# A change to a kernel

A Trainium2 kernel in Tile. Each change is traced through the code before it is run; then its result is given, and at the end why.

## The inputs

From the reference program:

~~~python
kernel_name = 'mk_sandwich_d1_jaxref_r4_72d827'
_drawn_inputs = setup_inputs
def setup_inputs(seed: int=0):
    np.random.seed(seed)
    _w = jnp.asarray
    def _L0_attn_setup():
        import jax, jax.numpy as jnp
        import numpy as np
        D_MODEL = 256
        NUM_HEADS = 16
        D_H = D_MODEL // NUM_HEADS
        BATCH, SEQ = (4, 512)
        key = jax.random.key(seed)
        kx, kq, kk, kv, ko = jax.random.split(key, 5)
        sigma = (2.0 / (D_MODEL + D_MODEL)) ** 0.5
        def trunc(k):
            return jax.random.truncated_normal(k, -3.0, 3.0, (D_MODEL, D_MODEL), dtype=jnp.float32) * sigma
        return {'x': jax.random.normal(kx, (BATCH, SEQ, D_MODEL), dtype=jnp.float32), 'Wq': trunc(kq), 'Wk': trunc(kk), 'Wv': trunc(kv), 'Wo': trunc(ko)}
    _L0_attn_in = _L0_attn_setup()
    def _L0_ffn_setup():
        import jax, jax.numpy as jnp
        import numpy as np
        ALPHA = 1.702
        LIMIT = 7.0
        TOP_K = 2
        key = jax.random.key(seed)
        ks = jax.random.split(key, 4)
        B, S, H, E, I = (2, 256, 256, 8, 512)
        return {'hidden_states': jax.random.normal(ks[0], (B, S, H), jnp.float32), 'router_weight': jax.random.normal(ks[1], (E, H), jnp.float32), 'router_bias': jnp.zeros((E,), jnp.float32), 'gate_up_proj': jax.random.normal(ks[2], (E, H, 2 * I), jnp.float32) * 0.02, 'gate_up_bias': jnp.zeros((E, 2 * I), jnp.float32), 'down_proj': jax.random.normal(ks[3], (E, I, H), jnp.float32) * 0.02, 'down_bias': jnp.zeros((E, H), jnp.float32)}
    _L0_ffn_in = _L0_ffn_setup()
    _d = {'L0_attn_x': _L0_attn_in['x'], 'L0_attn_Wq': _L0_attn_in['Wq'], 'L0_attn_Wk': _L0_attn_in['Wk'], 'L0_attn_Wv': _L0_attn_in['Wv'], 'L0_attn_Wo': _L0_attn_in['Wo'], 'L0_ffn_router_weight': _L0_ffn_in['router_weight'], 'L0_ffn_router_bias': _L0_ffn_in['router_bias'], 'L0_ffn_gate_up_proj': _L0_ffn_in['gate_up_proj'], 'L0_ffn_gate_up_bias': _L0_ffn_in['gate_up_bias'], 'L0_ffn_down_proj': _L0_ffn_in['down_proj'], 'L0_ffn_down_bias': _L0_ffn_in['down_bias']}
    _x0 = _d['L0_attn_x']
    _d['L0_attn_x'] = jax.random.normal(jax.random.fold_in(jax.random.key(seed), 1), (8, 1024, 256), dtype=_x0.dtype)
    del _x0
    return _d
def setup_inputs(seed=0):
    import zlib
    import numpy as np
    out = dict(_drawn_inputs(seed))
    spreads = {'L0_ffn_router_bias': (0.0, 0.486),
     'L0_ffn_gate_up_bias': (0.0, 0.1),
     'L0_ffn_down_bias': (0.0, 0.1)}
    factors = {}
    for name, (base, spread) in spreads.items():
        noise = np.random.default_rng([zlib.crc32(name.encode()), seed]).standard_normal(out[name].shape)
        drawn = base * np.exp(spread * noise) if base else spread * noise
        out[name] = jnp.asarray(drawn.astype(out[name].dtype))
    for name, factor in factors.items():
        out[name] = (out[name] * factor).astype(out[name].dtype)
    return out
~~~

## The kernel

This version passes the check below. Parts that the changes do not touch are left out, as marked.

~~~python
# ... lines 1 to 4 stand in the diff
from concourse import mybir
from concourse.bass import ds, ts
from concourse.masks import make_identity
from concourse._compat import with_exitstack
F32 = mybir.dt.float32
AF = mybir.ActivationFunctionType
ALU = mybir.AluOpType
AX = mybir.AxisListType
PSUM = bass.MemoryType.PSUM
P = 128
EPS = 1e-5
NEG = -3.0e38
ALPHA = 1.702
LIMIT = 7.0
def lockstep(*gens):
    live = list(gens)
    while live:
        for g in list(live):
            if next(g, "end") == "end":
                live.remove(g)
@with_exitstack
def attn_moe_kernel(
    ctx: ExitStack,
    tc: tile.TileContext,
    x: bass.AP,
    wq: bass.AP,
    wk: bass.AP,
    wv: bass.AP,
    wo: bass.AP,
    router_w: bass.AP,
    router_b: bass.AP,
    gate_up: bass.AP,
    gate_up_b: bass.AP,
    down: bass.AP,
    down_b: bass.AP,
    out: bass.AP,
):
    nc = tc.nc
    B, S, D = x.shape
# ... lines 44 to 50 stand in the diff
    NC = S // QC
    E = router_w.shape[0]
    FF = down.shape[1]
    FT = FF // P
    TB = 512
    NT = B * S // TB
    NTB = TB // P
    EA = 2
    const = ctx.enter_context(tc.tile_pool(name="const", bufs=1))
    small = ctx.enter_context(tc.tile_pool(name="small", bufs=4))
    dram = ctx.enter_context(tc.tile_pool(name="dram", bufs=1, space=bass.MemoryType.DRAM))
    x1_dram = [
        dram.tile([P, NTB, D], F32, tag=f"x1d{t}", name=f"x1d{t}") for t in range(NT)
    ]
    x_t = x.rearrange("b (t n p) d -> (b t) p n d", p=P, n=NTB)
    out_t = out.rearrange("b (t n p) d -> (b t) p n d", p=P, n=NTB)
    ident = const.tile([P, P], F32, name="ident")
    make_identity(nc, ident)
    nhalf = const.tile([P, NTB], F32, name="nhalf")
# ... lines 70 to 96 stand in the diff
    nc.gpsimd.affine_select(
        out=lower, in_=lower, compare_op=ALU.is_gt, fill=0.0,
        base=0, pattern=[[1, E], [-1, E]], channel_multiplier=0,
    )
    upper = const.tile([P, E, E], F32, name="upper")
    nc.gpsimd.memset(upper, 1.0)
    nc.gpsimd.affine_select(
# ... lines 104 to 134 stand in the diff
                ps = wps.tile([P, KT, P], F32, tag="wps")
# ... lines 136 to 164 stand in the diff
        for kt in range(KT):
            nc.tensor.transpose(ps[:, kt, :], rwr[:, ts(kt, P)], ident[:E, :E])
        nc.vector.tensor_copy(rwT, ps)
        gubr = wp.tile([E * 2 * FT, P], F32, tag="gubr")
        nc.sync.dma_start(out=gubr, in_=gate_up_b.rearrange("e (c p) -> (e c) p", p=P))
        ps = wps.tile([P, E * 2 * FT], F32, tag="wps")
        nc.tensor.transpose(ps, gubr, ident[: E * 2 * FT, : E * 2 * FT])
        nc.vector.tensor_copy(gub.rearrange("p e c -> p (e c)"), ps)
        nc.vector.tensor_scalar(gub[:, :, FT:], gub[:, :, FT:], 1.0, None, ALU.add)
        for n in range(NTB):
            nc.sync.dma_start(out=rbias[:, n, :], in_=router_b.partition_broadcast(P))
        nc.sync.dma_start(out=dnb, in_=down_b)
    def load_expert(e, wg, wd, i):
        nc.sync.dma_start(
            out=wg[:, i], in_=gate_up[e].rearrange("(t p) f -> p t f", p=P)
        )
        nc.sync.dma_start(out=wd[:, i], in_=down[e].rearrange("(t p) d -> p t d", p=P))
    def ln_stats(src, nb):
        st = small.tile([P, NTB, 6], F32, tag="st", name="st")
        mv = small.tile([P, NTB, 2], F32, tag="mv", name="mv")
        for n in range(nb):
            nc.vector.bn_stats(st[:, n, :], src[:, n, :])
            nc.vector.bn_aggr(mv[:, n, :], st[:, n, :])
        ve = small.tile([P, NTB], F32, tag="ve", name="ve")
        nc.vector.tensor_scalar(
            ve[:, :nb], mv[:, :nb, 1:2].rearrange("p n c -> p (n c)"), EPS, None, ALU.add
        )
        rstd = small.tile([P, NTB], F32, tag="rstd", name="rstd")
        nc.gpsimd.tensor_tensor(rstd[:, :nb], ve[:, :nb], nhalf[:, :nb], ALU.pow)
        return mv, rstd
    def ln_apply(dst, src, mv, rstd, n):
        nc.vector.tensor_scalar(
            dst, src, mv[:, n, 0:1], rstd[:, n : n + 1], ALU.subtract, ALU.mult
        )
# ... lines 199 to 219 stand in the diff
                xn = ap2.tile([P, NTB, D], F32, tag="xn", name=f"xn_{b}_{t}")
                for n in range(NTB):
                    ln_apply(xn[:, n, :], xt[:, t * NTB + n, :], mv, rstd, n)
                yield
                for kt in range(KT):
# ... lines 225 to 399 stand in the diff
    ps_gu = ctx.enter_context(tc.tile_pool(name="ps_gu", bufs=2, space=PSUM))
    ps_dn = ctx.enter_context(tc.tile_pool(name="ps_dn", bufs=2, space=PSUM))
    ps_x = ctx.enter_context(tc.tile_pool(name="ps_x", bufs=2, space=PSUM))
    def load_x1(t):
        x1 = m3.tile([P, NTB, D], F32, tag="x1", name=f"x1_{t}")
        nc.sync.dma_start(out=x1, in_=x1_dram[t])
        return x1
    x1s = {0: load_x1(0)}
    experts = [(wguA[:, e], wdnA[:, e]) for e in range(EA)]
    for e in range(EA, E):
        wg = wB.tile([P, 1, KT, 2 * FF], F32, name=f"wgu{e}")
        wd = wB.tile([P, 1, FT, D], F32, name=f"wdn{e}")
        load_expert(e, wg, wd, 0)
        experts.append((wg[:, 0], wd[:, 0]))
    def route(t, x1, res):
        mv, rstd = ln_stats(x1, NTB)
        xn = m2.tile([P, NTB, D], F32, tag="xn2", name=f"xn2_{t}")
        for n in range(NTB):
            ln_apply(xn[:, n, :], x1[:, n, :], mv, rstd, n)
        xT = m2.tile([P, KT, TB], F32, tag="xT", name=f"xT_{t}")
        for kt in range(KT):
            ps = ps_x.tile([P, NTB, P], F32, tag="x", name=f"x2ps_{t}_{kt}")
            for n in range(NTB):
                nc.tensor.transpose(ps[:, n, :], xn[:, n, ts(kt, P)], ident)
            nc.scalar.copy(xT[:, kt, :], ps.rearrange("p n c -> p (n c)"))
        yield
        lps = ps_x.tile([P, NTB, E], F32, tag="x", name=f"lps_{t}")
        for n in range(NTB):
            for kt in range(KT):
                nc.tensor.matmul(
                    lps[:, n, :], lhsT=xT[:, kt, ts(n, P)], rhs=rwT[:, kt, :],
                    start=(kt == 0), stop=(kt == KT - 1),
                )
        lg = m2.tile([P, NTB, E], F32, tag="lg", name=f"lg_{t}")
        nc.vector.tensor_tensor(lg, lps, rbias, ALU.add)
        mx = small.tile([P, NTB], F32, tag="lmx", name="lmx")
        nc.vector.tensor_reduce(mx, lg, AX.X, ALU.max)
        nc.vector.tensor_tensor(
            lg, lg, mx.unsqueeze(2).to_broadcast([P, NTB, E]), ALU.subtract
        )
        sc = m2.tile([P, NTB, E], F32, tag="sc", name=f"sc_{t}")
        nc.gpsimd.tensor_tensor(
            sc.rearrange("p n e -> p (n e)"), euler, lg.rearrange("p n e -> p (n e)"), ALU.pow
        )
        yield
        sm = small.tile([P, NTB], F32, tag="lsm", name="lsm")
        nc.vector.tensor_reduce(sm, sc, AX.X, ALU.add)
        nc.vector.reciprocal(sm, sm)
        nc.vector.tensor_tensor(
            sc, sc, sm.unsqueeze(2).to_broadcast([P, NTB, E]), ALU.mult
        )
        rank = m2.tile([P, NTB, E], F32, tag="rank", name=f"rank_{t}")
        for n in range(NTB):
            s_j = sc[:, n, :].unsqueeze(1).to_broadcast([P, E, E])
            s_e = sc[:, n, :].unsqueeze(2).to_broadcast([P, E, E])
            gt = small.tile([P, E, E], F32, tag="gt", name="gt")
            ge = small.tile([P, E, E], F32, tag="ge", name="ge")
            nc.vector.tensor_tensor(gt, s_j, s_e, ALU.is_gt)
            nc.vector.tensor_tensor(ge, s_j, s_e, ALU.is_ge)
            nc.vector.tensor_tensor(gt, gt, upper, ALU.mult)
            nc.vector.tensor_tensor(ge, ge, lower, ALU.mult)
            nc.vector.tensor_tensor(ge, ge, gt, ALU.add)
            nc.vector.tensor_reduce(rank[:, n, :], ge, AX.X, ALU.add)
        w = m2.tile([P, NTB, E], F32, tag="w", name=f"w_{t}")
        nc.vector.scalar_tensor_tensor(w, rank, 2.0, sc, ALU.is_lt, ALU.mult)
        yield
        wps = ps_x.tile([E, NTB, P], F32, tag="x", name=f"wps_{t}")
        for n in range(NTB):
            nc.tensor.transpose(wps[:, n, :], w[:, n, :], ident)
        wT = m2.tile([E, NTB, P], F32, tag="wT", name=f"wT_{t}")
        nc.scalar.copy(wT, wps)
        acc = m2.tile([P, NTB, D], F32, tag="acc", name=f"acc_{t}")
        for n2 in range(NTB // 2):
            bps = ps_x.tile([P, 2, D], F32, tag="x", name=f"bps_{t}_{n2}")
            for k in range(2):
                nc.tensor.matmul(
                    bps[:, k, :], lhsT=wT[:, n2 * 2 + k, :], rhs=dnb, start=True, stop=True
                )
            nc.scalar.copy(acc[:, ts(n2, 2), :], bps)
        res[t] = (xT, w, acc)
        yield
    def hidden(t, e, xT, act):
        wg = experts[e][0]
        for f in range(FT):
            ps = ps_gu.tile([P, 2, TB], F32, tag="gu", name=f"gu_{t}_{e}_{f}")
            for half in range(2):
                for kt in range(KT):
                    nc.tensor.matmul(
                        ps[:, half, :],
                        lhsT=wg[:, kt, ds(half * FF + f * P, P)],
                        rhs=xT[:, kt, :],
                        start=(kt == 0), stop=(kt == KT - 1),
                    )
            gt = m3.tile([P, TB], F32, tag="gate", name=f"gate_{t}_{e}_{f}")
            nc.vector.tensor_scalar(
                gt, ps[:, 0, :], gub[:, e, f : f + 1], LIMIT, ALU.add, ALU.min
            )
            sg = m3.tile([P, TB], F32, tag="sig", name=f"sig_{t}_{e}_{f}")
            nc.scalar.activation(sg, gt, AF.Sigmoid, scale=ALPHA)
            up = m3.tile([P, TB], F32, tag="up", name=f"up_{t}_{e}_{f}")
            nc.vector.tensor_scalar(
                up, ps[:, 1, :], gub[:, e, FT + f : FT + f + 1], LIMIT + 1.0, ALU.add, ALU.min
            )
            nc.gpsimd.tensor_tensor(sg, sg, gt, ALU.mult)
            nc.vector.scalar_tensor_tensor(
                act[:, f, :], up, 1.0 - LIMIT, sg, ALU.max, ALU.mult
            )
            yield
    def combine(t, e, act, w, acc):
        wd = experts[e][1]
        for n2 in range(NTB // 2):
            ps = ps_dn.tile([P, 2, D], F32, tag="dn", name=f"dn_{t}_{e}_{n2}")
            for k in range(2):
                for f in range(FT):
                    nc.tensor.matmul(
                        ps[:, k, :], lhsT=act[:, f, ts(n2 * 2 + k, P)], rhs=wd[:, f, :],
                        start=(f == 0), stop=(f == FT - 1),
                    )
            for k in range(2):
                n = n2 * 2 + k
                nc.vector.scalar_tensor_tensor(
                    acc[:, n, :], ps[:, k, :], w[:, n, e : e + 1], acc[:, n, :],
                    ALU.mult, ALU.add,
                )
            yield
    def conclude(t, x1, acc):
        mv, rstd = ln_stats(acc, NTB)
        for n in range(NTB):
            ln_apply(acc[:, n, :], acc[:, n, :], mv, rstd, n)
        o = m2.tile([P, NTB, D], F32, tag="o", name=f"o_{t}")
        nc.gpsimd.tensor_tensor(o, acc, x1, ALU.add)
        nc.sync.dma_start(out=out_t[t], in_=o)
        yield
    routed = {}
    lockstep(route(0, x1s[0], routed))
    behind = None
    for t in range(NT):
        if t + 1 < NT:
            x1s[t + 1] = load_x1(t + 1)
        xT, w, acc = routed.pop(t)
        for e in range(E):
            act = m2.tile([P, FT, TB], F32, tag="act", name=f"act_{t}_{e}")
            streams = [hidden(t, e, xT, act)]
            if behind is not None:
                streams.append(behind)
            if e == 4 and t + 1 < NT:
                streams.append(route(t + 1, x1s[t + 1], routed))
            lockstep(*streams)
            behind = combine(t, e, act, w, acc)
            if e == E - 1:
                behind = itertools.chain(behind, conclude(t, x1s.pop(t), acc))
    lockstep(behind)
# ... lines 552 to 557 left out
def kernel(**inputs):
    import numpy as _np
    import concourse.bacc as _bacc
    import concourse.tile as _tile
    from concourse import mybir as _mybir
    from concourse.bass_utils import run_bass_kernel_spmd as _run
    nc = _bacc.Bacc("TRN2", target_bir_lowering=False, num_devices=1)
    arrays, args = {}, []
    for name in _INS:
        a = _np.ascontiguousarray(inputs[name])
        arrays[f"in_{name}_dram"] = a
        args.append(
            nc.dram_tensor(
# ... lines 571 to 573 left out
    for i, (shape, dtype) in enumerate(_OUTS):
        dt = _mybir.dt.from_np(_np.dtype(dtype))
        args.append(nc.dram_tensor(f"out_{i}_dram", shape, dt, kind="ExternalOutput").ap())
# ... lines 577 to 581 left out
~~~

## The check

Each version is built for the chip and then run in the instruction-level simulator with its race detector on. The run must end, and the outputs must be finite and agree with the reference within bounds. A version can fail by a data race, a semaphore race, a deadlock, NaN or inf, wrong values, a read of memory that it has not written, or a refusal by the build. The simulator fills memory that was never written with NaN and refuses most reads of bytes that still belong to an earlier tile. Tile gives a tile its slot at its first write; tiles of one tag take their slots in the order in which the code first writes them, while other ready work may be reordered; a deadlock over slots is found when the kernel is built.

## Change 1, to the kernel above

~~~diff
--- before.py
+++ after.py
@@ -1,4 +1,5 @@
 import itertools
+from collections import deque
 from contextlib import ExitStack
 import concourse.bass as bass
 import concourse.tile as tile
@@ -44,7 +45,9 @@
     H = 16
     DH = D // H
     HS = 32
-    NG = H * HS // P
+    HG = P // HS
+    NG = H // HG
+    VS = DH + 1
     KT = D // P
     NB = S // P
     QC = 512
@@ -70,27 +73,11 @@
     nc.gpsimd.memset(nhalf, -0.5)
     euler = const.tile([P, NTB * E], F32, name="euler")
     nc.gpsimd.memset(euler, 2.718281828459045)
-    cmask = const.tile([P, P], F32, name="cmask")
+    cmask = const.tile([P, QC], F32, name="cmask")
     nc.gpsimd.memset(cmask, 0.0)
     nc.gpsimd.affine_select(
-        out=cmask, in_=cmask, compare_op=ALU.is_ge, fill=NEG,
+        out=cmask[:, QC - P :], in_=cmask[:, QC - P :], compare_op=ALU.is_ge, fill=NEG,
         base=0, pattern=[[-1, P]], channel_multiplier=1,
-    )
-    cmaskT = const.tile([P, 2, P], F32, name="cmaskT")
-    nc.gpsimd.memset(cmaskT, 0.0)
-    nc.gpsimd.affine_select(
-        out=cmaskT, in_=cmaskT, compare_op=ALU.is_ge, fill=NEG,
-        base=0, pattern=[[0, 2], [1, P]], channel_multiplier=-1,
-    )
-    spread = const.tile([P, P // HS, HS], F32, name="spread")
-    nc.gpsimd.memset(spread, 0.0)
-    nc.gpsimd.affine_select(
-        out=spread, in_=spread, compare_op=ALU.not_equal, fill=1.0,
-        base=-DH, pattern=[[-HS, P // HS], [0, HS]], channel_multiplier=1,
-    )
-    extra = const.tile([P, 1], F32, name="extra")
-    nc.vector.tensor_reduce(
-        extra, spread[:, :, 0:1].rearrange("p a c -> p (a c)"), AX.X, ALU.add
     )
     lower = const.tile([P, E, E], F32, name="lower")
     nc.gpsimd.memset(lower, 1.0)
@@ -104,31 +91,27 @@
         out=upper, in_=upper, compare_op=ALU.is_gt, fill=0.0,
         base=0, pattern=[[-1, E], [1, E]], channel_multiplier=0,
     )
-    wqT = const.tile([P, KT, H, HS], F32, name="wqT")
-    wkT = const.tile([P, KT, H, HS], F32, name="wkT")
-    wvT = const.tile([P, KT, D], F32, name="wvT")
-    woT = const.tile([P, NG, D], F32, name="woT")
+    wT = {
+        name: const.tile([P, KT, D], F32, name=f"w{name}T") for name in ("q", "k", "v", "o")
+    }
     rwT = const.tile([P, KT, E], F32, name="rwT")
     rbias = const.tile([P, NTB, E], F32, name="rbias")
     gub = const.tile([P, E, 2 * FT], F32, name="gub")
     dnb = const.tile([E, D], F32, name="dnb")
     wguA = const.tile([P, EA, KT, 2 * FF], F32, name="wguA")
     wdnA = const.tile([P, EA, FT, D], F32, name="wdnA")
-    xpool = tc.tile_pool(name="xload", bufs=2)
     attn = ExitStack()
-    xp = attn.enter_context(xpool)
+    xp = attn.enter_context(tc.tile_pool(name="xload", bufs=2))
     def load_x(b):
         xt = xp.tile([P, NB, D], F32, tag="x", name=f"x_{b}")
         for t in range(NB // NTB):
             nc.sync.dma_start(out=xt[:, ts(t, NTB), :], in_=x_t[b * (NB // NTB) + t])
         return xt
-    x_cur = load_x(0)
+    xs = {0: load_x(0)}
     with tc.tile_pool(name="wprep", bufs=2) as wp, tc.tile_pool(
         name="wprep_ps", bufs=2, space=PSUM
     ) as wps:
-        nc.gpsimd.memset(wqT, 0.0)
-        nc.gpsimd.memset(wkT, 0.0)
-        for w, wT, padded in ((wq, wqT, True), (wk, wkT, True), (wv, wvT, False)):
+        for name, w in (("q", wq), ("k", wk), ("v", wv), ("o", wo)):
             wr = wp.tile([P, KT, D], F32, tag="wr")
             nc.sync.dma_start(out=wr, in_=w.rearrange("(t p) i -> p t i", p=P))
             for kt in range(KT):
@@ -136,29 +119,10 @@
                 for ot in range(KT):
                     nc.tensor.transpose(ps[:, ot, :], wr[:, ot, ts(kt, P)], ident)
                 psf = ps.rearrange("p t o -> p (t o)")
-                if padded:
-                    nc.vector.tensor_copy(
-                        wT[:, kt, :, 0:DH], psf.rearrange("p (h d) -> p h d", d=DH)
-                    )
+                if name == "q":
+                    nc.scalar.activation(wT[name][:, kt, :], psf, AF.Copy, scale=DH**-0.5)
                 else:
-                    nc.vector.tensor_copy(wT[:, kt, :], psf)
-        wor = wp.tile([P, KT, D], F32, tag="wr")
-        nc.sync.dma_start(out=wor, in_=wo.rearrange("(t p) i -> p t i", p=P))
-        wop = wp.tile([P, KT, H, HS], F32, tag="wop")
-        nc.gpsimd.memset(wop, 0.0)
-        for ot in range(KT):
-            nc.vector.tensor_copy(
-                wop[:, ot, :, 0:DH], wor[:, ot, :].rearrange("p (h d) -> p h d", d=DH)
-            )
-        for g in range(NG):
-            ps = wps.tile([P, KT, P], F32, tag="wps")
-            for ot in range(KT):
-                nc.tensor.transpose(
-                    ps[:, ot, :],
-                    wop[:, ot, ts(g, P // HS), :].rearrange("p h c -> p (h c)"),
-                    ident,
-                )
-            nc.vector.tensor_copy(woT[:, g, :], ps.rearrange("p t o -> p (t o)"))
+                    nc.vector.tensor_copy(wT[name][:, kt, :], psf)
         rwr = wp.tile([E, D], F32, tag="rwr")
         nc.sync.dma_start(out=rwr, in_=router_w)
         ps = wps.tile([P, KT, E], F32, tag="wps")
@@ -199,21 +163,25 @@
     with attn:
         ap1 = attn.enter_context(tc.tile_pool(name="attn1", bufs=1))
         ap2 = attn.enter_context(tc.tile_pool(name="attn2", bufs=2))
-        ptp = attn.enter_context(tc.tile_pool(name="pt", bufs=4))
-        ps_a = attn.enter_context(tc.tile_pool(name="ps_a", bufs=2, space=PSUM))
-        ps_b = attn.enter_context(tc.tile_pool(name="ps_b", bufs=2, space=PSUM))
+        ptp = attn.enter_context(tc.tile_pool(name="pt", bufs=3))
+        ps_a = attn.enter_context(tc.tile_pool(name="ps_a", bufs=3, space=PSUM))
+        ps_b = attn.enter_context(tc.tile_pool(name="ps_b", bufs=3, space=PSUM))
         ps_v = attn.enter_context(tc.tile_pool(name="ps_v", bufs=1, space=PSUM))
         ps_m = attn.enter_context(tc.tile_pool(name="ps_m", bufs=1, space=PSUM))
-        vpads, mpads = [], []
+        NU = 4
+        vps, qPs, kPs = [], [], []
         for i in range(2):
-            vp = ap1.tile([P, NB, H, HS], F32, name=f"vpad{i}")
-            nc.gpsimd.memset(vp, 0.0)
-            nc.gpsimd.memset(vp[:, :, :, DH : DH + 1], 1.0)
-            vpads.append(vp)
-            mp = ap1.tile([P, NB, P // HS, HS], F32, name=f"mpad{i}")
-            nc.gpsimd.memset(mp, 0.0)
-            mpads.append(mp)
-        def prep(b, xt, xnT):
+            vp = ap1.tile([P, NB, H * VS + HS - VS], F32, name=f"vpad{i}")
+            nc.gpsimd.memset(vp, 1.0)
+            vps.append(vp)
+        for i in range(NU):
+            qPs.append(ap1.tile([P, S], F32, name=f"qP{i}"))
+            kp = ap1.tile([P, S], F32, name=f"kP{i}")
+            nc.gpsimd.memset(kp, 1.0)
+            kPs.append(kp)
+        def prep(b):
+            xt = xs[b]
+            xnT = ap1.tile([P, KT, S], F32, tag="xnT", name=f"xnT_{b}")
             for t in range(NB // NTB):
                 mv, rstd = ln_stats(xt[:, ts(t, NTB), :], NTB)
                 yield
@@ -225,175 +193,242 @@
                     ps = ps_m.tile([P, NTB, P], F32, tag="m", name=f"xps_{b}_{t}_{kt}")
                     for n in range(NTB):
                         nc.tensor.transpose(ps[:, n, :], xn[:, n, ts(kt, P)], ident)
-                    nc.vector.tensor_copy(
-                        xnT[:, kt, ts(t, TB)], ps.rearrange("p n c -> p (n c)")
-                    )
+                    nc.scalar.copy(xnT[:, kt, ts(t, TB)], ps.rearrange("p n c -> p (n c)"))
                     yield
-            for n in range(NB):
-                ps = ps_m.tile([P, D], F32, tag="m", name=f"vps_{b}_{n}")
-                for kt in range(KT):
-                    nc.tensor.matmul(
-                        ps, lhsT=xnT[:, kt, ts(n, P)], rhs=wvT[:, kt, :],
-                        start=(kt == 0), stop=(kt == KT - 1),
-                    )
-                nc.vector.tensor_copy(
-                    vpads[b % 2][:, n, :, 0:DH], ps.rearrange("p (h d) -> p h d", d=DH)
+            for n2 in range(NB // 2):
+                ps = ps_m.tile([P, 2, D], F32, tag="m", name=f"vps_{b}_{n2}")
+                for k in range(2):
+                    for kt in range(KT):
+                        nc.tensor.matmul(
+                            ps[:, k, :], lhsT=xnT[:, kt, ts(2 * n2 + k, P)], rhs=wT["v"][:, kt, :],
+                            start=(kt == 0), stop=(kt == KT - 1),
+                        )
+                nc.scalar.copy(
+                    vps[b % 2][:, ts(n2, 2), : H * VS].rearrange(
+                        "p n (h c) -> p n h c", c=VS
+                    )[:, :, :, :DH],
+                    ps.rearrange("p n (h d) -> p n h d", d=DH),
                 )
                 yield
-        def maxima(b, g, xnT, res):
-            qT = ap1.tile([P, S], F32, tag="qT", name=f"qT_{b}_{g}")
-            kT = ap2.tile([P, S], F32, tag="kT", name=f"kT_{b}_{g}")
-            for c in range(NC):
-                for w, dst in ((wqT, qT), (wkT, kT)):
-                    ps = ps_m.tile([P, QC], F32, tag="m", name=f"pj_{b}_{g}_{c}")
+            for g2 in range(NG // 2):
+                for name, dsts in (("q", qPs), ("k", kPs)):
+                    un = ap2.tile([P, S], F32, tag="un", name=f"un{name}_{b}_{g2}")
+                    for c in range(NC):
+                        ps = ps_m.tile([P, QC], F32, tag="m", name=f"pj{name}_{b}_{g2}_{c}")
+                        for kt in range(KT):
+                            nc.tensor.matmul(
+                                ps, lhsT=wT[name][:, kt, ts(g2, P)], rhs=xnT[:, kt, ts(c, QC)],
+                                start=(kt == 0), stop=(kt == KT - 1),
+                            )
+                        nc.scalar.copy(un[:, ts(c, QC)], ps)
+                        yield
+                    for k in range(2):
+                        dst = dsts[(b * NG + 2 * g2 + k) % NU]
+                        for hh in range(HG):
+                            nc.sync.dma_start(
+                                out=dst[ds(hh * HS, DH), :],
+                                in_=un[ds((k * HG + hh) * DH, DH), :],
+                            )
+                    yield
+        A_TILES, B_TILES = [], []
+        for c in reversed(range(NC)):
+            i0, n = c * QC // P, QC // P
+            A_TILES += [(i0 + i, cc, QC) for cc in range(c) for i in range(n)]
+            A_TILES += [(i0 + i, c, (i + 1) * P) for i in reversed(range(n))]
+            B_TILES += [(c, j, max(0, (j - i0) * P)) for j in range(i0 + n)]
+        def maxima_tiles(u):
+            b, g = divmod(u, NG)
+            qP, kP = qPs[u % NU], kPs[u % NU]
+            mx = ap2.tile([P, HG, NB, NC], F32, tag="mx", name=f"mx_{u}")
+            nc.gpsimd.memset(mx, NEG)
+            def rows(c):
+                n = QC // P
+                nm = ap2.tile([P, HG, n], F32, tag="nm", name=f"nm_{u}_{c}")
+                nc.vector.tensor_reduce(nm, mx[:, :, ts(c, n), :], AX.X, ALU.max, negate=True)
+                yield
+                ps = ps_m.tile([HG * n, P], F32, tag="m", name=f"nmps_{u}_{c}")
+                nc.tensor.transpose(ps, nm.rearrange("p h i -> p (h i)"), ident)
+                nmT = ap2.tile([HG * n, P], F32, tag="nmT", name=f"nmT_{u}_{c}")
+                nc.vector.tensor_copy(nmT, ps)
+                for hh in range(HG):
+                    nc.sync.dma_start(
+                        out=qP[hh * HS + DH : hh * HS + DH + 1, ts(c, QC)].rearrange(
+                            "o (i q) -> o i q", q=P
+                        ),
+                        in_=nmT[ts(hh, n), :],
+                    )
+                yield
+            left = {c: sum(i * P // QC == c for i, _, _ in A_TILES) for c in range(NC)}
+            def head(k, hh):
+                i, c, w = A_TILES[k]
+                r = ds(hh * HS, DH)
+                ps = ps_a.tile([P, QC], F32, tag="a", name=f"sa_{u}_{k}_{hh}")
+                nc.tensor.matmul(
+                    ps[:, :w], lhsT=qP[r, ts(i, P)], rhs=kP[r, ds(c * QC, w)],
+                    start=True, stop=True,
+                )
+                def reduce():
+                    m = mx[:, hh, i, c : c + 1]
+                    if c == i * P // QC:
+                        nc.vector.tensor_tensor_reduce(
+                            out=ps[:, :w], in0=ps[:, :w], in1=cmask[:, QC - w :],
+                            scale=1.0, scalar=NEG, op0=ALU.add, op1=ALU.max, accum_out=m,
+                        )
+                    else:
+                        nc.vector.tensor_reduce(m, ps[:, :w], AX.X, ALU.max)
+                    if hh == HG - 1 or hh == 1:
+                        pass
+                return reduce
+            def done(k):
+                c = A_TILES[k][0] * P // QC
+                left[c] -= 1
+                if not left[c]:
+                    back.appendleft(rows(c))
+            return head, done
+        def values_tiles(u):
+            b, g = divmod(u, NG)
+            qP, kP, vp = qPs[u % NU], kPs[u % NU], vps[b % 2]
+            state = {}
+            def head(k, hh):
+                c, j, off = B_TILES[k]
+                if k not in state:
+                    state[k] = ptp.tile([P, HG, QC], F32, tag="pT", name=f"pT_{u}_{k}")
+                pT = state[k]
+                r = ds(hh * HS, VS)
+                ps = ps_b.tile([P, QC], F32, tag="b", name=f"sb_{u}_{k}_{hh}")
+                nc.tensor.matmul(
+                    ps[:, off:], lhsT=kP[r, ts(j, P)], rhs=qP[r, ds(c * QC + off, QC - off)],
+                    start=True, stop=True,
+                )
+                def exps():
+                    nc.scalar.activation(pT[:, hh, off:], ps[:, off:], AF.Exp)
+                return exps
+            def masked(k):
+                c, j, off = B_TILES[k]
+                if j * P >= c * QC:
+                    d = state[k][:, :, off : off + P]
+                    nc.gpsimd.affine_select(
+                        out=d, in_=d, compare_op=ALU.is_ge, fill=0.0,
+                        base=0, pattern=[[0, HG], [1, P]], channel_multiplier=-1,
+                    )
+            def weighted(k):
+                c, j, off = B_TILES[k]
+                last = j == (c + 1) * QC // P - 1
+                if j == 0:
+                    state["av"] = ps_v.tile([P, QC], F32, tag="v", name=f"av_{u}_{c}")
+                av, pT = state["av"], state.pop(k)
+                for hh in range(HG):
+                    nc.tensor.matmul(
+                        av[ds(hh * HS, HS), off:],
+                        lhsT=vp[:, j, ds((g * HG + hh) * VS, HS)],
+                        rhs=pT[:, hh, off:],
+                        start=(j == 0), stop=last,
+                    )
+                if last:
+                    avs = ap2.tile([P, QC], F32, tag="avs", name=f"avs_{u}_{c}")
+                    nc.scalar.copy(avs, av)
+                    back.appendleft(normalize(u, c, avs))
+            return head, masked, weighted
+        a_toks = {}
+        def normalize(u, c, avs):
+            b, g = divmod(u, NG)
+            n = QC // P
+            if (b, c) not in a_toks:
+                a_toks[b, c] = ap2.tile([P, n, H, DH], F32, tag=f"atok{c}", name=f"atok_{b}_{c}")
+            a = a_toks[b, c]
+            ps = ps_m.tile([P, n, P], F32, tag="m", name=f"avt_{u}_{c}")
+            for i in range(n):
+                nc.tensor.transpose(ps[:, i, :], avs[:, ts(i, P)], ident)
+            ph = ps.rearrange("p i (h r) -> p i h r", r=HS)
+            rec = ap2.tile([P, n, HG], F32, tag="rec", name=f"rec_{u}_{c}")
+            nc.vector.reciprocal(rec, ph[:, :, :, DH : DH + 1].rearrange("p i h o -> p i (h o)"))
+            nc.vector.tensor_tensor(
+                a[:, :, ts(g, HG), :], ph[:, :, :, :DH],
+                rec.unsqueeze(3).to_broadcast([P, n, HG, DH]), ALU.mult,
+            )
+            if g == NG - 1:
+                back.append(finish(b, c))
+            yield
+        def finish(b, c):
+            a = a_toks.pop((b, c)).rearrange("p n h d -> p n (h d)")
+            aT = ap2.tile([P, KT, QC], F32, tag="aT", name=f"aT_{b}_{c}")
+            for kt in range(KT):
+                ps = ps_m.tile([P, NTB, P], F32, tag="m", name=f"aps_{b}_{c}_{kt}")
+                for n in range(NTB):
+                    nc.tensor.transpose(ps[:, n, :], a[:, n, ts(kt, P)], ident)
+                nc.scalar.copy(aT[:, kt, :], ps.rearrange("p n q -> p (n q)"))
+                yield
+            y = ap2.tile([P, NTB, D], F32, tag="y", name=f"y_{b}_{c}")
+            for n2 in range(NTB // 2):
+                ps = ps_m.tile([P, 2, D], F32, tag="m", name=f"yps_{b}_{c}_{n2}")
+                for k in range(2):
                     for kt in range(KT):
                         nc.tensor.matmul(
-                            ps,
-                            lhsT=w[:, kt, ts(g, P // HS), :].rearrange("p h c -> p (h c)"),
-                            rhs=xnT[:, kt, ts(c, QC)],
+                            ps[:, k, :], lhsT=aT[:, kt, ts(n2 * 2 + k, P)], rhs=wT["o"][:, kt, :],
                             start=(kt == 0), stop=(kt == KT - 1),
                         )
-                    if dst is qT:
-                        nc.scalar.activation(dst[:, ts(c, QC)], ps, AF.Copy, scale=DH**-0.5)
-                    else:
-                        nc.vector.tensor_scalar(dst[:, ts(c, QC)], ps, extra, None, ALU.add)
-                    yield
-            mx = ap2.tile([P, P // HS, NB, NC], F32, tag="mx", name=f"mx_{b}_{g}")
-            nc.gpsimd.memset(mx, NEG)
-            for i in range(NB):
-                for c in range((i * P) // QC + 1):
-                    w = min(QC, (i + 1) * P - c * QC)
-                    for hh in range(P // HS):
-                        ps = ps_a.tile([P, QC], F32, tag="a", name=f"sa_{b}_{g}_{i}_{c}_{hh}")
-                        r = ds(hh * HS, HS)
-                        nc.tensor.matmul(
-                            ps[:, :w], lhsT=qT[r, ts(i, P)], rhs=kT[r, ds(c * QC, w)],
-                            start=True, stop=True,
-                        )
-                        if c == (i * P) // QC:
-                            nc.vector.tensor_tensor(
-                                ps[:, w - P : w], ps[:, w - P : w], cmask, ALU.add
-                            )
-                        nc.vector.tensor_reduce(
-                            mx[:, hh, i, c : c + 1], ps[:, :w], AX.X, ALU.max
-                        )
-                        if hh % 2:
-                            yield
-            mp = mpads[g % 2]
-            nc.vector.tensor_reduce(
-                mp[:, :, :, DH : DH + 1].rearrange("p i h c -> p h (i c)"),
-                mx, AX.X, ALU.max, negate=True,
-            )
-            qA = ap2.tile([P, S], F32, tag="qA", name=f"qA_{b}_{g}")
-            for c in range(NC):
-                ps = ps_m.tile([P, QC // P, P], F32, tag="m", name=f"mt_{b}_{g}_{c}")
-                for i in range(QC // P):
-                    nc.tensor.transpose(
-                        ps[:, i, :],
-                        mp[:, c * (QC // P) + i].rearrange("p h c -> p (h c)"),
-                        ident,
-                    )
-                nc.vector.tensor_tensor(
-                    qA[:, ts(c, QC)], qT[:, ts(c, QC)], ps.rearrange("p i q -> p (i q)"), ALU.add
-                )
+                nc.scalar.copy(y[:, ts(n2, 2), :], ps)
                 yield
-            res[(b, g)] = (qA, kT)
-        def values(b, g, qA, kT, aT):
-            vp = vpads[b % 2]
-            for c in range(NC):
-                av = ps_v.tile([P, QC], F32, tag="v", name=f"av_{b}_{g}_{c}")
-                nj = (c + 1) * QC // P
-                pending = []
-                def weighted(j, pr, pT, off):
-                    for i in range(2):
-                        hh = 2 * pr + i
-                        nc.tensor.matmul(
-                            av[ds(hh * HS, HS), off:],
-                            lhsT=vp[:, j, g * (P // HS) + hh, :],
-                            rhs=pT[:, i, off:],
-                            start=(j == 0), stop=(j == nj - 1),
-                        )
-                for j in range(nj):
-                    off = max(0, j * P - c * QC)
-                    for pr in range(2):
-                        ps = ps_b.tile([P, 2, QC], F32, tag="b", name=f"sb_{b}_{g}_{c}_{j}_{pr}")
-                        for i in range(2):
-                            r = ds((2 * pr + i) * HS, HS)
-                            nc.tensor.matmul(
-                                ps[:, i, off:], lhsT=kT[r, ts(j, P)],
-                                rhs=qA[r, ds(c * QC + off, QC - off)],
-                                start=True, stop=True,
-                            )
-                        if j * P >= c * QC:
-                            nc.vector.tensor_tensor(
-                                ps[:, :, off : off + P], ps[:, :, off : off + P], cmaskT, ALU.add
-                            )
-                        pT = ptp.tile([P, 2, QC], F32, tag="pT", name=f"pT_{b}_{g}_{c}_{j}_{pr}")
-                        nc.scalar.activation(pT[:, :, off:], ps[:, :, off:], AF.Exp)
-                        pending.append((j, pr, pT, off))
-                        if len(pending) > 2:
-                            weighted(*pending.pop(0))
-                        yield
-                for p in pending:
-                    weighted(*p)
-                avs = ap2.tile([P, QC], F32, tag="avs", name=f"avs_{b}_{g}_{c}")
-                nc.scalar.copy(avs, av)
-                yield
-                ps = ps_m.tile([P, QC], F32, tag="m", name=f"sum_{b}_{g}_{c}")
-                nc.tensor.matmul(
-                    ps, lhsT=spread.rearrange("p a c -> p (a c)"), rhs=avs, start=True, stop=True
-                )
-                rec = ap2.tile([P, QC], F32, tag="rec", name=f"rec_{b}_{g}_{c}")
-                nc.vector.reciprocal(rec, ps)
-                nc.gpsimd.tensor_tensor(aT[:, g, ts(c, QC)], avs, rec, ALU.mult)
-                yield
-        def finish(b, xt, aT):
-            for t in range(NB // NTB):
-                y = ap2.tile([P, NTB, D], F32, tag="y", name=f"y_{b}_{t}")
-                for n2 in range(NTB // 2):
-                    ps = ps_m.tile([P, 2, D], F32, tag="m", name=f"yps_{b}_{t}_{n2}")
-                    for k in range(2):
-                        n = t * NTB + n2 * 2 + k
-                        for g in range(NG):
-                            nc.tensor.matmul(
-                                ps[:, k, :], lhsT=aT[:, g, ts(n, P)], rhs=woT[:, g, :],
-                                start=(g == 0), stop=(g == NG - 1),
-                            )
-                    nc.scalar.copy(y[:, ts(n2, 2), :], ps)
-                    yield
-                mv, rstd = ln_stats(y, NTB)
-                for n in range(NTB):
-                    ln_apply(y[:, n, :], y[:, n, :], mv, rstd, n)
-                nc.gpsimd.tensor_tensor(y, y, xt[:, ts(t, NTB), :], ALU.add)
-                nc.sync.dma_start(out=x1_dram[b * (NB // NTB) + t], in_=y)
-                yield
-        def new_xnT(b):
-            return ap2.tile([P, KT, S], F32, tag="xnT", name=f"xnT_{b}")
-        xs, xnTs, aTs, res = {0: x_cur}, {0: new_xnT(0)}, {}, {}
-        lockstep(prep(0, xs[0], xnTs[0]))
-        units = [(b, g) for b in range(B) for g in range(NG)]
-        for s in range(len(units) + 1):
-            streams = []
-            if s < len(units):
-                b, g = units[s]
+            mv, rstd = ln_stats(y, NTB)
+            yield
+            for n in range(NTB):
+                ln_apply(y[:, n, :], y[:, n, :], mv, rstd, n)
+            nc.gpsimd.tensor_tensor(y, y, xs[b][:, ts(c, NTB), :], ALU.add)
+            nc.sync.dma_start(out=x1_dram[b * NC + c], in_=y)
+            yield
+        back = deque()
+        def pump(n):
+            while n and back:
+                job = back[0]
+                if next(job, "end") == "end":
+                    back.remove(job)
+                else:
+                    n -= 1
+        K = len(A_TILES)
+        DELAY = 2
+        for _ in prep(0):
+            pass
+        second, late = None, deque()
+        for u in range(B * NG + 1):
+            first = None
+            if u < B * NG:
+                b, g = divmod(u, NG)
+                if 0 < u <= EA:
+                    load_expert(u - 1, wguA, wdnA, u - 1)
                 if g == 0 and b + 1 < B:
                     xs[b + 1] = load_x(b + 1)
-                if 0 < s <= EA:
-                    load_expert(s - 1, wguA, wdnA, s - 1)
-                first = maxima(b, g, xnTs[b], res)
-                if g == 2 and b + 1 < B:
-                    xnTs[b + 1] = new_xnT(b + 1)
-                    first = itertools.chain(first, prep(b + 1, xs[b + 1], xnTs[b + 1]))
-                streams.append(first)
-            if s > 0:
-                b, g = units[s - 1]
-                if g == 0:
-                    aTs[b] = ap1.tile([P, NG, S], F32, tag="aT", name=f"aT_{b}")
-                second = values(b, g, *res.pop((b, g)), aTs[b])
-                if g == NG - 1:
-                    second = itertools.chain(second, finish(b, xs[b], aTs[b]))
-                streams.append(second)
-            lockstep(*streams)
+                    preparing = prep(b + 1)
+                    back.append(preparing)
+                first = maxima_tiles(u)
+            for k in range(K):
+                if second:
+                    state_v = second
+                for pair in range(2):
+                    after = []
+                    if first:
+                        after += [first[0](k, 2 * pair + i) for i in range(2)]
+                    if second:
+                        after += [second[0](k, 2 * (1 - pair) + i) for i in range(2)]
+                    for f in after:
+                        f()
+                if first:
+                    first[1](k)
+                if second:
+                    second[1](k)
+                    late.append((second[2], k))
+                if len(late) > DELAY or (late and not second):
+                    f, kk = late.popleft()
+                    f(kk)
+                pump(2 if back and len(back) > 2 else 1)
+            if u < B * NG and g == NG - 1 and b + 1 < B:
+                while preparing in back:
+                    pump(1)
+            second = values_tiles(u) if first else None
+        while late:
+            f, kk = late.popleft()
+            f(kk)
+        while back:
+            pump(1)
     wB = ctx.enter_context(tc.tile_pool(name="wB", bufs=1))
     m2 = ctx.enter_context(tc.tile_pool(name="moe2", bufs=2))
     m3 = ctx.enter_context(tc.tile_pool(name="moe3", bufs=3))
~~~

### Trace

1. Hunks in order.
 - Import of `deque`. Constants become `HG = 4`, `NG = 4`, `VS = 17`.
 - `cmask` widens to [128, 512]; `cmaskT`, `spread` and `extra` go.
 - The weights become `wT[q,k,v,o]`, unpadded, prepared through tags `wr` and `wps`.
 - `xs = {0: load_x(0)}` on pool `xload` (tag `x`, bufs=2).
 - PSUM pools become `ps_a` 3, `ps_b` 3, `ps_v` 1, `ps_m` 1.
 - New persistent buffers: `vps` (2), `qPs` and `kPs` (`NU = 4`). `xnT` moves to bufs=1.
 - `prep` now also projects q and k, and spreads heads by DMA into `qPs`/`kPs`.
 - `rows`, `normalize` and `finish` are scheduled by `back` and `pump`.

2. Sizes. S=1024 gives NB=8, NC=2 and B=8. PSUM is 3+3+1+1 = 8 banks, with every tile at most 2 KiB. SBUF in the attention phase, in KiB: wT 8, cmask 2, wguA 16, wdnA 8, x 16, vpad about 18, qP and kP 32, xnT 8, un 8, xn 8, pT 24, atok 16, aT 8, y 8, avs 4, small things a few. That is near 190 against about 208, so space holds.

3. Are the padded operands fully written? `vp` is memset to 1.0 over 16*17+15 = 287 columns; the last slice starts at 15*17 = 255 and ends at 287, in bounds. `kP` is memset to 1.0, so row `hh*32+16` stays one. `qP` has no memset, but the reads take 16 or 17 rows; row 16 comes from the `nmT` DMA in `rows`, the others from `prep`. Rows 17 to 31 are never read. Every read row has a writer.

4. Operand rules. `tensor_tensor_reduce` has one PSUM input (`ps`) and one SBUF input (`cmask`), within the one-PSUM-input limit of the vector engine. GpSimd touches only SBUF (`affine_select` on `pT`, memsets). The four `av` matmuls land in four different quadrants, so their `start` flags do not clear each other. The `nmT` DMA pairs an [1, 4, 128] destination with a [4, 128] source; element counts agree, and whether the builder accepts the extra unit dimension is not printed.

5. Tile lists. For c=1, A gets 4 full tiles and 4 diagonal ones, and B gets 8. For c=0, A gets 4 and B gets 4. Both lists have 12 entries, so `K = 12` serves both. `rows(1)` enters at k=7 and `rows(0)` at k=11. Values of the next unit begin with c=1 and reach c=0 at k=8, after `rows(0)` has taken its second step. The maxima are ready in code order.

6. Does `prep(b+1)` overwrite live q or k? Its target is `dsts[(b * NG + 2 * g2 + k) % NU]`; with NG = NU = 4, batch 1 head group 0 goes to `qPs[0]`, the buffer of unit 0. `prep(1)` enters `back` at u=0. Its steps: 4 per t, so 8; 4 for v; then two projection steps; step 15 issues the q DMAs into `qPs[0]` and `qPs[1]`.
 In u=0, pumps k=0..6 give 7 steps; k=7 and k=8 go to `rows(1)`; k=9 and k=10 give steps 8 and 9; k=11 goes to `rows(0)`. In u=1, k=0 finishes `rows(0)`, and k=1..6 give steps 10 to 15.
 So at u=1, k=6, batch 1's q replaces `qPs[0]` and `qPs[1]` in code order, while unit 1's maxima tiles 7 to 11, values(0) tiles 7 to 11 and all of values(1) are still to read them. Tile preserves that order, so those reads get batch 1's q: finite and wrong. This is a value fault if the kernel gets to run.

7. Can slots be granted? Pool `xload` has two `x` slots: x_0, x_1, then x_2. `xs[b + 1] = load_x(b + 1)` for b=1 is at u=4 and needs x_0's slot. A release depends on all accessors of x_0, among them `nc.gpsimd.tensor_tensor(y, y, xs[b][:, ts(c, NTB), :], ALU.add)` in `finish(0, c)`.
 When is `finish(0, c)` created? Only from `normalize` with `g == NG - 1`, that is unit 3, whose values run as `second` during u=4. With `DELAY = 2`, weighted(7) runs at u=4, k=9, and only then is `normalize(3, 1)` pushed; `finish(0, 1)` is then put at the right end.

8. What comes before it in code? At u=4 `back.append(preparing)` queues `prep(2)`. At k=0 the front job is unit 3's `rows(0)`; at k=1 that ends and `prep(2)` takes its first step, `ln_stats(xt[:, ts(t, NTB), :], NTB)`, first-writing tags `st` and `mv` from x_2. Later steps first-write `xn` and `m`. `finish(0, 1)` stands behind `prep(2)`, so its own `st`, `mv` and `m` tiles come later in code order.

9. Could reordering rescue this by delaying the x_2 load? Tiles of one tag are first written in code order. `ps_m` has one buffer, tag `m`. `prep(2)`'s `xps_2_0_0` precedes `nmps_4`, `avt_3_1`, `aps_0_1` and `yps_0_1` on that tag. Then: x_2's DMA waits for x_0's release; the release waits for `finish(0, c)`; `finish` waits for its `aps` and `yps` tiles in `m`; these wait for `xps_2_0_0` to be written; that needs `xn_2_0`, which needs x_2. The circle closes whatever the engine order. The earlier code had the same load at `g == 0`, but chained `prep` on at `g == 2`, after `finish(b-1)` had been written in the preceding iterations, so no `m` tile of it stood ahead.

10. Earlier iterations: x_1 at u=0 takes the free second slot, and `xnT` with one buffer is rewritten only after `prep(0)` has finished. No circle there. `while preparing in back` at u=3 only drains `prep(1)`, and so does not produce `finish(0)`.

11. Ranking. Step 9's slot circle is certain and would be found while the kernel is built, before any number is computed. Step 6's overwrite is also certain but needs a run. A builder refusal of the `nmT` DMA shape is possible but has no printed support. The expected first failure is a deadlock over slots around x_2.

Verdict before the run: it deadlocks (chance of passing: 3 in 100).

### Result

The version deadlocked.

~~~text
DeadlockException: Deadlock detected!
Tile x_2_1876 (needed by I-1877, InstDMACopy from kernel.py::108) is waiting for a slot of tag 'x' of pool 'xload' (bufs=2); all of that tag's slots are held by x_0_112, x_1_372.
Tile mx_7_3328 (needed by I-3329, InstMemset from kernel.py::243) is waiting for a slot of tag 'mx' of pool 'attn2' (bufs=2); all of that tag's slots are held by mx_5_2350, mx_6_2856.
If the tiles on a line above must be live at the same time, raise bufs= for their tag or give some of them another tag.
  line 612, in kernel: with _tile.TileContext(nc) as tc:
~~~

## Trying a fix

Steps 7 to 9 found it: x_2 waits for tag 'x', held by x_0 and x_1, and mx_7 waits behind mx_5 and mx_6. `prep(b + 1)` must queue behind `finish(b - 1)`. Step 6's overwrite of `qPs`/`kPs` needs the projections timed by buffer too.

~~~diff
--- before.py
+++ after.py
@@ -170,5 +170,5 @@
         ps_m = attn.enter_context(tc.tile_pool(name="ps_m", bufs=1, space=PSUM))
         NU = 4
-        vps, qPs, kPs = [], [], []
+        vps, qPs, kPs, xnTs = [], [], [], {}
         for i in range(2):
             vp = ap1.tile([P, NB, H * VS + HS - VS], F32, name=f"vpad{i}")
@@ -182,5 +182,5 @@
         def prep(b):
             xt = xs[b]
-            xnT = ap1.tile([P, KT, S], F32, tag="xnT", name=f"xnT_{b}")
+            xnT = xnTs[b] = ap1.tile([P, KT, S], F32, tag="xnT", name=f"xnT_{b}")
             for t in range(NB // NTB):
                 mv, rstd = ln_stats(xt[:, ts(t, NTB), :], NTB)
@@ -211,5 +211,7 @@
                 )
                 yield
-            for g2 in range(NG // 2):
+        def project(b, halves):
+            xnT = xnTs[b]
+            for g2 in halves:
                 for name, dsts in (("q", qPs), ("k", kPs)):
                     un = ap2.tile([P, S], F32, tag="un", name=f"un{name}_{b}_{g2}")
@@ -387,9 +389,9 @@
         K = len(A_TILES)
         DELAY = 2
-        for _ in prep(0):
+        for _ in itertools.chain(prep(0), project(0, range(NG // 2))):
             pass
         second, late = None, deque()
         for u in range(B * NG + 1):
-            first = None
+            first, preparing = None, None
             if u < B * NG:
                 b, g = divmod(u, NG)
@@ -398,5 +400,11 @@
                 if g == 0 and b + 1 < B:
                     xs[b + 1] = load_x(b + 1)
-                    preparing = prep(b + 1)
+                if g == 1 and b > 0:
+                    preparing = project(b, [1])
+                if g == 2 and b + 1 < B:
+                    back.append(prep(b + 1))
+                if g == 3 and b + 1 < B:
+                    preparing = project(b + 1, [0])
+                if preparing is not None:
                     back.append(preparing)
                 first = maxima_tiles(u)
@@ -421,7 +429,6 @@
                     f(kk)
                 pump(2 if back and len(back) > 2 else 1)
-            if u < B * NG and g == NG - 1 and b + 1 < B:
-                while preparing in back:
-                    pump(1)
+            while preparing in back:
+                pump(1)
             second = values_tiles(u) if first else None
         while late:
~~~

Both `finish(b - 1)` jobs are queued by u=4b+1, k=1, ahead of `prep(b + 1)` at u=4b+2. Buffers 0 and 1 are refilled at u=4b+3, after values(4b+1), and 2 and 3 at u=4b+5, after values(4b+3). The delay also keeps v of batch b-1 until its last weighted tile. No space is added. The risk left is in operations that have not run yet, such as `tensor_tensor_reduce` and the `nmT` DMA. Chance of passing: 77 in 100.

The patched version passed the check.

The pass confirms that the slot circle is gone and the outputs agree; the patched version was not run on a chip. No run removed the circle and left the projections inside `prep`, so the overwrite of step 6 was never seen failing. The patch cures the circle and keeps four q and k buffers and the shared queue. It gives up starting `prep(b + 1)` two units earlier. The load stays at `g == 0`, and no other place needs mending.

## Why change 1 failed

The deciding rule is the stated one that tiles of one tag are first written in code order; when all of a tag's slots are held, a slot request can therefore be met only if the last reader of at least one of the tiles that hold them does not wait, through such a tag, for a consumer of the new tile. Before the change, starting `prep` at `g == 2` protected the load. For `qPs` and `kPs` the rule is different: persistent tiles get no fresh slot, so Tile keeps the overwrite in code order. Before, `qA` and `kT` were pool tiles, new for each unit.

On a chip. The build stops while the instructions are being ordered, so no program exists and nothing reaches a chip.

The trace in hindsight. The forecast was right, and steps 7 to 9 decided it. Step 10 is false in "only drains `prep(1)`": `prep(1)` has 24 yields (8 + 4 + 12), the last taken at u=2, k=9, so the loop at u=3 pumps nothing. Its conclusion still holds.

Step 6's second fault recounts correctly (15th step at u=1, k=6), but no run reached it. The trace missed a third of the same kind. In the failing version's code order, `prep(2)` takes steps 9 and 10 at u=5, k=0 and rewrites the first four token tiles of `vps[0]`. The last weighted tile of unit 3, emitted at u=5, k=1, still reads one of them, j=3. Starting `prep` at `g == 2` removes this too.

The doubt in steps 4 and 11 about the `nmT` DMA shape is closed: the patched version keeps that DMA, builds and passes.

To carry over. When work is moved into a shared queue of generators, check for each prefetched tile that the last reader of the slot it takes is emitted before any consumer of the new tile claims a tile of a tag that the reader's work also needs; more buffers for that tag do not lift its first-write order. Then check each persistent buffer: its refill must be emitted after the last read of the old contents.
